# Graph attention over typed nodes, then a gated sixteen-expert feed-forward layer

A Trainium2 kernel in raw Bass, and a series of changes to it. Each change is traced through the code, then its result is given.

`prepare` sorts edges into records and builds the key and value table. `messages` then walks `NI` = 452 items of 512 edges through three rotating buffers, with peeled items around a hardware loop. For each item the Pool engine gathers rows, the Vector engine keeps a running maximum per node, head and direction and rescales the sums in `acc`, and the Activation and Tensor engines supply exponentials and products. `finish` adds the typed projection and normalises it, picks two of 16 experts per node, and runs every expert with weights in two alternating buffers and PSUM banks `psH` and `psE`. Order between engines comes from counted semaphores; on the Vector engine `Chain` increments one after an instruction and waits for it before the next, and `Tick` keeps a threshold in a register.

## The inputs

The reference program's inputs, by name, type and shape:

~~~text
x: float32 [3125, 256]
src: int32 [103125]
dst: int32 [103125]
edge_attr_5: float32 [103125, 5]
node_type_19: int32 [3125]
L0_gnn_Wk: float32 [19, 256, 192]
L0_gnn_bk: float32 [19, 192]
L0_gnn_Wq: float32 [19, 256, 192]
L0_gnn_bq: float32 [19, 192]
L0_gnn_Wv: float32 [19, 256, 192]
L0_gnn_bv: float32 [19, 192]
L0_gnn_Wa: float32 [19, 512, 256]
L0_gnn_ba: float32 [19, 256]
L0_gnn_gamma: float32 [19, 256]
L0_gnn_beta: float32 [19, 256]
L0_gnn_w_time: float32 [32]
L0_gnn_b_time: float32 [32]
L0_mix_wq: float32 [256, 256]
L0_mix_bq: float32 [256]
L0_mix_wk: float32 [256, 256]
L0_mix_bk: float32 [256]
L0_mix_wv: float32 [256, 256]
L0_mix_bv: float32 [256]
L0_mix_wo: float32 [256, 256]
L0_mix_bo: float32 [256]
L0_ffn_gate_w: float32 [256, 16]
L0_ffn_gate_b: float32 [16]
L0_ffn_w1: float32 [16, 256, 512]
L0_ffn_b1: float32 [16, 512]
L0_ffn_w2: float32 [16, 512, 256]
L0_ffn_b2: float32 [16, 256]
L0_ffn_gamma: float32 [256]
L0_ffn_beta: float32 [256]
~~~

## The kernel

This version passes the check below. Parts that the changes do not touch are left out, as marked.

~~~python
from contextlib import ExitStack, contextmanager
import numpy as np
import concourse.bass as bass
from concourse import mybir
F32 = mybir.dt.float32
BF16 = mybir.dt.bfloat16
I32 = mybir.dt.int32
ALU = mybir.AluOpType
ACT = mybir.ActivationFunctionType
AX = mybir.AxisListType
P = 128
N = 3125
D = 256
NB = (N + P - 1) // P
NP = NB * P
LAST = N - (NB - 1) * P
E = 103125
ET = (E + P - 1) // P
EP = ET * P
ELAST = E - (P - 1) * ET
TYPES = 19
TD = 32
PROJ = 192
HEADS = 4
DK = 56
VW = HEADS * DK
QKV = 2 * PROJ + DK
S = 4
ITEM = S * P
GUARD = ITEM
DIR_ROWS = EP + GUARD
DIRS = 2
REC = 5
NI = E // ITEM * DIRS + NB * DIRS
NI += (2 - NI) % 3
SLOTS = NB * DIRS
PAYW = HEADS * (DK + 1)
ACCW = PAYW + TD
TABLE_ROWS = NP + P
BIG = 1e30
MAGIC = 12582912.0
SCALE = 1.0 / float(np.sqrt(DK))
EPS = 1e-5
CHUNK = 13
EXPERTS = 16
FF = 512
MH = 8
MD = D // MH
class Chain:
    def __init__(self, eng, sem):
        self.eng, self.sem, self.n, self.term = eng, sem, 0, 0
    def __call__(self, ins):
        ins.then_inc(self.sem, 1)
        self.n += 1
        self.eng.wait_ge(self.sem, self.term + self.n)
    @contextmanager
    def loop(self, count, per):
        start = self.n
        with self.eng.Fori(0, count) as i:
            self.term = i * per
            yield i
            assert self.n - start == per, (self.n - start, per)
        self.n, self.term = start + per * count, 0
class Tick:
    def __init__(self, eng, sem, step, first, name):
        self.eng, self.sem, self.step = eng, sem, step
        self.reg = eng.alloc_register(name)
        eng.reg_mov(self.reg, first)
    def __call__(self, value=None):
        self.eng.wait_ge(self.sem, self.reg if value is None else value)
        self.eng.reg_add(self.reg, self.reg, self.step)
def bc(ap, axis, count):
    shape = list(ap.shape)
    shape.insert(axis, count)
    return ap.unsqueeze(axis).broadcast_to(shape)
def layer_norm(nc, link, act, src, sq, out, mean, var, std, s_var, s_std, turn):
    link(nc.vector.tensor_reduce(mean, src, AX.X, ALU.add))
    link(nc.vector.tensor_scalar(mean, mean, -1.0 / D, None, ALU.mult))
    link(nc.vector.tensor_tensor(out, src, bc(mean, 2, D), ALU.add))
    link(nc.vector.tensor_tensor(sq, out, out, ALU.mult))
    nc.vector.tensor_reduce(var, sq, AX.X, ALU.add).then_inc(s_var, 1)
    link.eng.wait_ge(s_std, turn)
    link(nc.vector.reciprocal(std, std))
    link(nc.vector.tensor_tensor(out, out, bc(std, 2, D), ALU.mult))
def build(nc, a, out):
    with ExitStack() as whole:
        def keep(name, shape, dt=F32):
            return whole.enter_context(nc.sbuf_tensor(name, shape, dt))
        rec_d = nc.dram_tensor("records", [DIRS * DIR_ROWS, REC], F32, kind="Internal").ap()
        kv_d = nc.dram_tensor("kv_table", [TABLE_ROWS, 2 * PROJ], F32, kind="Internal").ap()
        mix_d = nc.dram_tensor("mix_rows", [NP, D], F32, kind="Internal").ap()
        agg_d = nc.dram_tensor("agg_rows", [NP, D], F32, kind="Internal").ap()
# ... lines 93 to 98 left out
        with ExitStack() as edges:
            def hold(name, shape, dt=F32):
                return edges.enter_context(nc.sbuf_tensor(name, shape, dt))
# ... lines 102 to 111 left out
def prepare(nc, a, rec_d, kv_d, mix_d, consts, ident, identb, iota, qtab,
            item_blk, item_qblk, item_row, item_base, types, xn):
    with ExitStack() as ctx:
        def sb(name, shape, dt=F32):
            return ctx.enter_context(nc.sbuf_tensor(name, shape, dt))
        def ps(name, shape, dt=F32):
            return ctx.enter_context(nc.psum_tensor(name, shape, dt))
        def sem(name):
            return ctx.enter_context(nc.semaphore(name))
# ... lines 121 to 128 left out
        KB = NB + 1
# ... lines 130 to 145 left out
        WK = sb("WK", [P, 2, TYPES, QKV])
# ... lines 147 to 158 left out
        def carve(shape, rows=P):
            size = int(np.prod(shape))
            lo, place[0] = place[0], place[0] + size
            v = WK[:, :, :, :].rearrange("p a b c -> p (a b c)")[0:rows, lo:lo + size]
            names = "abc"[:len(shape)]
            return v.rearrange(f"p ({' '.join(names)}) -> p {' '.join(names)}", **dict(zip(names, shape)))
# ... lines 165 to 297 left out
                def fill(u, c, first):
                    if not first:
                        nscat[u]()
                    for n, v in cols:
                        nc.gpsimd.tensor_copy(stage[u][:, :, n], v[:, bass.ds(c * CHUNK, CHUNK)]).then_inc(s_copied, 1)
                    nc.gpsimd.tensor_copy(spos[u][:, :], pos[:, d, bass.ds(c * CHUNK, CHUNK)]).then_inc(s_copied, 1)
                    ncopy()
                    for t in range(CHUNK):
                        pool.indirect_dma_start(
                            out=rec_d, out_offset=bass.IndirectOffsetOnAxis(ap=spos[u][:, t:t + 1], axis=0),
                            in_=stage[u][:, t, :], in_offset=None).then_inc(s_scat[u], 16)
# ... lines 309 to 317 left out
        def _(act):
            act.wait_ge(s_attr, 32)
            at = WK[:, :, :, :].rearrange("p a b c -> p (a b c)")[:, 0:ET * 5].rearrange("p (t c) -> p c t", c=5)
            act.wait_ge(s_clear, 5)
            nc.scalar.activation(logs[:, :, :], at[:, 0:3, :], ACT.Ln, bias=1.0).then_inc(s_log, 1)
            act.wait_ge(s_var, 1)
            nc.scalar.activation(stat[:, 2, :], stat[:, 1, :], ACT.Sqrt, bias=consts[:, 0:1], scale=1.0 / D).then_inc(s_std, 1)
            turned = Tick(act, s_psT, 1, 1, "turned")
            with act.Fori(0, NB) as b:
                turned()
                nc.scalar.copy(xnT[:, :, bass.ds(b * P, P)], psT).then_inc(s_xT, 1)
            act.wait_ge(s_gout, 48)
            with act.Fori(0, NB) as b:
                act.wait_ge(s_mm, b * TYPES + TYPES)
                act.wait_ge(s_kvout, b * 16)
                lo = DK - TD
# ... lines 334 to 359 left out
        def _(dve):
# ... lines 361 to 436 left out
            with dve.Fori(0, NB) as b:
                dve.wait_ge(s_psT, b)
                nc.vector.tensor_copy(xs[:, :], xn[:, bass.ds(b, 1), :].rearrange("p b d -> p (b d)")).then_inc(s_xs, 1)
            def head_sum(dst, src):
                link(nc.vector.tensor_tensor(dst, src[..., 0:DK], src[..., DK:2 * DK], ALU.add))
                link(nc.vector.tensor_tensor(dst, dst, src[..., 2 * DK:3 * DK], ALU.add))
                link(nc.vector.tensor_tensor(dst[..., 0:PROJ - 3 * DK], dst[..., 0:PROJ - 3 * DK], src[..., 3 * DK:PROJ], ALU.add))
# ... lines 444 to 451 left out
            with dve.Fori(0, NB) as b:
# ... lines 453 to 455 left out
                for t in range(TYPES):
                    dve.wait_ge(s_mm, b * TYPES + max(t - 2, 0))
                    nc.vector.scalar_tensor_tensor(xm[t % 3][:, :, :], bc(types[:, cols], 1, 2), float(t), xnT[:, :, cols],
                                                   ALU.is_equal, ALU.mult).then_inc(s_mask, 1)
# ... lines 460 to 493 left out
        def _(pe):
# ... lines 495 to 500 left out
            with pe.Fori(0, NB) as b:
                pe.wait_ge(s_xs, b + 1)
                pe.wait_ge(s_xT, b)
                nc.tensor.transpose(psT[:, 0, :], xs[:, 0:P], ident[:, :])
                nc.tensor.transpose(psT[:, 1, :], xs[:, P:D], ident[:, :]).then_inc(s_psT, 1)
            pe.wait_ge(s_wsum, 1)
            pe.wait_ge(s_wqfree, 2)
# ... lines 508 to 553 left out
class Item:
    def __init__(self, c, i=None):
        self.c, self.i = c, i
        self.u = c % 3
        self.n = self.count()
        self.j = c // 3 if i is None else i + c // 3
    def exists(self):
        return self.i is not None or 0 <= self.c < NI
    def count(self, plus=0, times=1, gap=0):
        const = (self.c + plus) * times - gap
        return const if self.i is None else self.i * (3 * times) + const
def each_item(eng, body):
    for n in range(3):
        body(Item(n))
    with eng.Fori(0, NI // 3 - 1) as i:
        for u in range(3):
            body(Item(3 + u, i))
    for n in range(NI // 3 * 3, NI):
        body(Item(n))
def each_step(eng, body, link=None, per=0):
    def step(s):
        body(Item(s - 1), Item(s), Item(s + 1))
    step(-1)
    step(0)
    count = (NI - 2) // 3
    loop = link.loop(count, 3 * per) if link else eng.Fori(0, count)
    with loop as i:
        for k in range(3):
            body(*(Item(k + m, i) for m in range(3)))
    step(NI - 1)
    step(NI)
def wait(eng, sem, value):
    if not isinstance(value, int) or value > 0:
        eng.wait_ge(sem, value)
def messages(nc, a, rec_d, kv_d, agg_d, consts, ident, identb, iota, qtab,
             item_blk, item_qblk, item_row, item_base):
    with ExitStack() as ctx:
        def sb(name, shape, dt=F32):
            return ctx.enter_context(nc.sbuf_tensor(name, shape, dt))
        def ps(name, shape, dt=F32):
            return ctx.enter_context(nc.psum_tensor(name, shape, dt))
        def sem(name):
            return ctx.enter_context(nc.semaphore(name))
        def three(name, shape, dt=F32):
            return [sb(f"{name}{u}", shape, dt) for u in range(3)]
        ROW = TD + 2 * PROJ + TD
# ... lines 600 to 659 left out
        s_sum = sem("s_sum")
        s_out = sem("s_out2")
        block = ctx.enter_context(nc.Block())
        @block.sync
        def _(sp):
            sp.dma_start(wt[:, 0, :], a["L0_gnn_w_time"].rearrange("(o n) -> o n", o=1).broadcast_to([P, TD])).then_inc(s_wt, 16)
            sp.dma_start(wt[:, 1, :], a["L0_gnn_b_time"].rearrange("(o n) -> o n", o=1).broadcast_to([P, TD])).then_inc(s_wt, 16)
            def load(it):
                row = sp.value_load(item_row[0:1, bass.ds(it.n, 1)], min_val=0, max_val=DIRS * DIR_ROWS - ITEM)
                sp.lower_val(row * REC * 4)
                if it.i is not None:
                    sp.lower_val(it.count(-2, 2))
                wait(sp, s_oh, it.count(-2))
                wait(sp, s_ph, it.count(-2, 2))
                sp.dma_start(rec[it.u][:, :, :].rearrange("p s c -> p (s c)"),
                             rec_d[bass.ds(row, ITEM), :].rearrange("(p s) c -> p (s c)", p=P)).then_inc(s_rec[it.u], 16)
            each_item(sp, load)
            sp.wait_ge(s_sum, 2)
            sp.dma_start(agg_d.rearrange("(b p) d -> p b d", p=P), acc[:, 0:NB, 0:D]).then_inc(s_out, 16)
            sp.wait_ge(s_out, 16)
        @block.gpsimd
        def _(pool):
            have_rec = [Tick(pool, s_rec[u], 16, 16, f"have_rec{u}") for u in range(3)]
            have_idx = Tick(pool, s_idx, 1, 1, "have_idx")
            kv_free = Tick(pool, s_pay, 1, 1, "kv_free")
            def gather(it):
                u = it.u
                if it.i is not None or it.c >= 3:
                    kv_free(it.count(-2) if it.i is None else None)
                have_rec[u](it.j * 16 + 16 if it.i is None else None)
                nc.gpsimd.tensor_copy(idx[u][:, :], rec[u][:, :, 1]).then_inc(s_idx, 1)
                have_idx(it.c + 1 if it.i is None else None)
                for j in range(S):
                    pool.indirect_dma_start(out=kv[u][:, j, TD:TD + 2 * PROJ], out_offset=None, in_=kv_d,
                                            in_offset=bass.IndirectOffsetOnAxis(ap=idx[u][:, j:j + 1], axis=0)).then_inc(s_kv[u], 16)
                if it.i is None and it.c == 0:
                    pool.wait_ge(s_set, 1)
                wait(pool, s_fr, it.count(-2))
                nc.gpsimd.tensor_tensor(ph[u][:, :, :, :], bc(rec[u][:, :, 2:5], 3, TD),
                                        bc(bc(wt[:, 0, :], 1, 3), 1, S), ALU.mult).then_inc(s_ph, 1)
                pool.wait_ge(s_ph, it.count(1, 2, 1))
                nc.gpsimd.tensor_tensor(ph[u][:, :, :, :].rearrange("p s e d -> p (s e) d"), ph[u][:, :, :, :].rearrange("p s e d -> p (s e) d"),
                                        bc(wt[:, 1, :], 1, 3 * S), ALU.add).then_inc(s_ph, 1)
            each_item(pool, gather)
        @block.scalar
        def _(act):
            act.wait_ge(s_set, 1)
            def step(last, it, nxt):
                if last.exists():
                    u = last.u
# ... lines 710 to 716 left out
                if nxt.exists():
# ... lines 718 to 720 left out
                    act.wait_ge(s_oh, nxt.n + 1)
                    wait(act, s_b[HEADS - 1], nxt.count(-2))
                    nc.scalar.activation(noh[u][:, :, :], oh[u][:, :, :], ACT.Identity, bias=consts[:, 2:3], scale=BIG).then_inc(s_noh, 1)
                    act.wait_ge(s_ot, nxt.n + 1)
                    wait(act, s_mg, nxt.count(-2))
                    nc.scalar.copy(oht[u][:, :, :], psOT[:, :, :]).then_inc(s_oht, 1)
                    act.wait_ge(s_fr, nxt.n + 1)
                    wait(act, s_pay, nxt.count(-2))
                    wait(act, s_agg, nxt.count(-2))
                    turn = -6.283185
                    kv_ends = kv[u][:, :, :]
# ... lines 732 to 735 left out
                if it.exists():
                    act.wait_ge(s_m, it.n + 1)
                    nc.scalar.activation(alpha[it.u][:, :], dm[it.u][:, :], ACT.Exp).then_inc(s_alpha, 1)
            each_step(act, step)
        @block.vector
        def _(dve):
# ... lines 742 to 750 left out
            link(nc.vector.tensor_scalar(wt[:, 1, :], wt[:, 1, :], turn, 0.25, ALU.mult, ALU.add))
            nc.vector.memset(top[:, :], 0.0).then_inc(s_set, 1)
            def step(last, it, nxt):
                if last.exists():
# ... lines 755 to 774 left out
                if nxt.exists():
                    u = nxt.u
                    dve.wait_ge(s_rec[u], nxt.j * 16 + 16)
                    link(nc.vector.tensor_scalar(centre[:, :], rec[u][:, :, 0], item_base[:, bass.ds(nxt.n, 1)], None, ALU.subtract))
                    wait(dve, s_agg, nxt.count(-2))
                    nc.vector.tensor_tensor(oh[u][:, :, :], bc(iota[:, :], 1, S), bc(centre[:, :], 2, P), ALU.is_equal).then_inc(s_oh, 1)
                    dve.wait_ge(s_whole, nxt.n + 1)
                    nc.vector.scalar_tensor_tensor(fr[u][:, :, :, :], fr[u][:, :, :, :], -MAGIC, ph[u][:, :, :, :], ALU.add, ALU.subtract).then_inc(s_fr, 1)
                if it.exists():
                    u = it.u
                    slot = dve.value_load(item_blk[0:1, bass.ds(it.n, 1)], min_val=0, max_val=SLOTS - 1)
                    for h in range(HEADS):
                        dve.wait_ge(s_b[h], it.n + 1)
                        ins = nc.vector.tensor_reduce(top[:, h:h + 1], psB[h][:, :, :].rearrange("p s n -> p (s n)"), AX.X, ALU.max)
                    link(ins)
                    m = mstate[:, bass.ds(slot, 1), :].rearrange("p b h -> p (b h)")
                    link(nc.vector.tensor_tensor(mnew[u][:, :], m, top[:, :], ALU.max))
                    link(nc.vector.tensor_tensor(dm[u][:, :], m, mnew[u][:, :], ALU.subtract))
                    link(nc.vector.tensor_tensor(m, m, top[:, :], ALU.max))
                    nc.vector.tensor_scalar(top[:, :], top[:, :], 0.0, None, ALU.mult).then_inc(s_m, 1)
                if last.exists():
                    u = last.u
                    slot = dve.value_load(item_blk[0:1, bass.ds(last.n, 1)], min_val=0, max_val=SLOTS - 1)
                    dve.wait_ge(s_alpha, last.n + 1)
                    wait(dve, s_acc, last.n)
                    row = acc[:, bass.ds(slot, 1), :].rearrange("p b w -> p (b w)")
                    heads = row[:, 0:PAYW].rearrange("p (h d) -> p h d", h=HEADS)
                    link(nc.vector.tensor_tensor(heads, heads, bc(alpha[u][:, :], 2, DK + 1), ALU.mult))
                    dve.wait_ge(s_agg, last.n + 1)
                    nc.vector.tensor_tensor(row, row, psA[:, 0:ACCW], ALU.add).then_inc(s_acc, 1)
            each_step(dve, step, link, 10)
            dve.wait_ge(s_acc, NI)
            heads = acc[:, :, 0:PAYW].rearrange("p b (h d) -> p b h d", h=HEADS)
            link(nc.vector.tensor_scalar(den[:, :, :], heads[:, :, :, 0], 1e-16, None, ALU.add))
            link(nc.vector.reciprocal(den[:, :, :], den[:, :, :]))
            link(nc.vector.tensor_tensor(heads[:, :, :, 1:DK + 1], heads[:, :, :, 1:DK + 1], bc(den[:, :, :], 3, DK), ALU.mult))
            link(nc.vector.tensor_tensor(heads[:, 0:NB, :, 1:DK + 1], heads[:, 0:NB, :, 1:DK + 1], heads[:, NB:SLOTS, :, 1:DK + 1], ALU.add))
# ... lines 812 to 817 left out
        def _(pe):
            def step(last, it, nxt):
                if it.exists():
                    u = it.u
# ... lines 822 to 861 left out
def finish(nc, a, agg_d, mix_d, consts, ident, types, xn, out):
    with ExitStack() as ctx:
        def sb(name, shape, dt=F32):
            return ctx.enter_context(nc.sbuf_tensor(name, shape, dt))
        def ps(name, shape, dt=F32):
            return ctx.enter_context(nc.psum_tensor(name, shape, dt))
        def sem(name):
            return ctx.enter_context(nc.semaphore(name))
        BC = 5
        HALF = BC * P // 2
        CH = NB // BC
        FC = FF // P
        x1 = sb("x1", [P, NB, D])
        mix = sb("mix", [P, NB, D])
        WA = sb("WA", [P, 2, TYPES, D])
# ... lines 877 to 896 left out
        G = sb("G", [P, NB, EXPERTS])
# ... lines 898 to 902 left out
        GT = sb("GT", [EXPERTS, P])
        w1 = [sb(f"w1_{i}", [P, 2, FF]) for i in range(2)]
        w2 = [sb(f"w2_{i}", [P, FC, D]) for i in range(2)]
        h = [sb(f"h{i}", [P, FC, 2, HALF]) for i in range(2)]
        gamma = sb("gamma", [P, D])
        beta = sb("beta", [P, D])
        psT = ps("psT3", [P, 4, P])[:, 0:2, :]
        psY = ps("psY", [P, 512])
        psW = ps("psW", [P, 512])
        psH = [ps(f"psH{i}", [P, 512]) for i in range(3)] + [psW]
        psE = [ps(f"psE{i}", [P, 512]) for i in range(2)]
        names = ("s_x s_mixl s_wa s_rows s_wsum s_iota s_dve3 s_aggT s_aggTs s_mask s_mm s_var s_std s_stage s_blk "
                 "s_tT s_tTs s_lg s_lgs s_g s_gT s_gTs s_gb s_gbs s_small s_h s_hs s_e s_es s_final s_out s_ones s_bn").split()
        q = {n: sem(n + "_f") for n in names}
        s_agg = [sem(f"s_agg_f{i}") for i in range(2)]
        s_ww = [sem(f"s_ww_f{i}") for i in range(2)]
        s_raw = [sem(f"s_raw_f{i}") for i in range(2)]
        block = ctx.enter_context(nc.Block())
        @block.sync
        def _(sp):
# ... lines 923 to 926 left out
            for n, w in enumerate(("ba", "gamma", "beta")):
                sp.dma_start(rows[:, n, :], a["L0_gnn_" + w]).then_inc(q["s_rows"], 16)
            sp.wait_ge(q["s_ones"], 1)
            sp.dma_start(x1[:, 0:NB - 1, :], a["x"][0:(NB - 1) * P, :].rearrange("(b p) d -> p b d", p=P)).then_inc(q["s_x"], 16)
            sp.dma_start(x1[0:LAST, NB - 1, :], a["x"][(NB - 1) * P:N, :]).then_inc(q["s_x"], 16)
            sp.dma_start(mix[:, :, :], mix_d.rearrange("(b p) d -> p b d", p=P)).then_inc(q["s_mixl"], 16)
            sp.dma_start(gw[:, :, :], a["L0_ffn_gate_w"].rearrange("(c p) e -> p c e", p=P)).then_inc(q["s_small"], 16)
            sp.dma_start(gb[:, :], a["L0_ffn_gate_b"].rearrange("(o e) -> o e", o=1)).then_inc(q["s_small"], 16)
            sp.dma_start(b1[:, :, :], a["L0_ffn_b1"].rearrange("e (c p) -> p e c", p=P), allow_slow_non_contiguous=True).then_inc(q["s_small"], 16)
            sp.dma_start(b2[:, :], a["L0_ffn_b2"]).then_inc(q["s_small"], 16)
            sp.dma_start(gamma[:, :], a["L0_ffn_gamma"].rearrange("(o e) -> o e", o=1).broadcast_to([P, D])).then_inc(q["s_small"], 16)
            sp.dma_start(beta[:, :], a["L0_ffn_beta"].rearrange("(o e) -> o e", o=1).broadcast_to([P, D])).then_inc(q["s_small"], 16)
            sp.wait_ge(q["s_wsum"], 1)
            sp.dma_start(raw[:, :, :], wa[:, D + P:2 * D, :].rearrange("t i o -> i t o")).then_inc(s_raw[1], 16)
            def load_agg(i, b, used):
                sp.lower_val(b * P * D * 4)
                wait(sp, q["s_aggT"], used)
                sp.dma_start(agg[i][:, :], agg_d[bass.ds(b * P, P), :]).then_inc(s_agg[i], 16)
            load_agg(0, 0, 0)
            with sp.Fori(0, NB // 2) as b:
                load_agg(1, b * 2 + 1, b * 2)
                load_agg(0, b * 2 + 2, b * 2 + 1)
            def load_expert(i, e):
                sp.dma_start(w1[i][:, :, :], a["L0_ffn_w1"][bass.ds(e, 1), :, :].rearrange("o (c p) f -> p (o c) f", p=P)).then_inc(s_ww[i], 16)
                sp.dma_start(w2[i][:, :, :], a["L0_ffn_w2"][bass.ds(e, 1), :, :].rearrange("o (c p) f -> p (o c) f", p=P)).then_inc(s_ww[i], 16)
            load_expert(0, 0)
            load_expert(1, 1)
            with sp.Fori(0, EXPERTS // 2 - 1) as g:
                for i in range(2):
                    e = g * 2 + (2 + i)
                    sp.lower_val(e * D * FF * 4)
                    sp.wait_ge(q["s_e"], g * (2 * NB) + (1 + i) * NB)
                    load_expert(i, e)
            sp.wait_ge(q["s_final"], 1)
            sp.dma_start(out[0:(NB - 1) * P, :].rearrange("(b p) d -> p b d", p=P), x1[:, 0:NB - 1, :]).then_inc(q["s_out"], 16)
            sp.dma_start(out[(NB - 1) * P:N, :], x1[0:LAST, NB - 1, :]).then_inc(q["s_out"], 16)
            sp.wait_ge(q["s_out"], 32)
        @block.gpsimd
        def _(pool):
            nc.gpsimd.iota(pidx_i[:, :], pattern=[[0, 1]], base=0, channel_multiplier=1).then_inc(q["s_iota"], 1)
            nc.gpsimd.iota(ex_i[:, :], pattern=[[1, EXPERTS]], base=0, channel_multiplier=0).then_inc(q["s_iota"], 1)
        @block.scalar
        def _(act):
            with act.Fori(0, NB) as b:
                act.wait_ge(q["s_aggT"], b + 1)
                act.wait_ge(q["s_mask"], b * (TYPES + 1))
                nc.scalar.copy(aggT[:, :, :], psT).then_inc(q["s_aggTs"], 1)
                act.wait_ge(q["s_var"], b + 1)
                nc.scalar.activation(std1[:, :], mv[:, 1:2], ACT.Sqrt, bias=consts[:, 0:1]).then_inc(q["s_std"], 1)
            act.wait_ge(q["s_var"], NB + 1)
            nc.scalar.activation(stat[:, 2, :], stat[:, 1, :], ACT.Sqrt, bias=consts[:, 0:1], scale=1.0 / D).then_inc(q["s_std"], 1)
            turned = Tick(act, q["s_tT"], 1, 1, "turned2")
            with act.Fori(0, NB) as b:
                turned()
                nc.scalar.copy(x2T[:, :, bass.ds(b * P, P)], psT).then_inc(q["s_tTs"], 1)
            act.wait_ge(q["s_g"], 1)
            nc.scalar.activation(gs[:, 3, :], gs[:, 2, :], ACT.Exp).then_inc(q["s_g"], 1)
            with act.Fori(0, NB) as b:
                act.wait_ge(q["s_gT"], b + 1)
                nc.scalar.copy(GT[:, :], psY[0:EXPERTS, 0:P]).then_inc(q["s_gTs"], 1)
            hidden = Tick(act, q["s_h"], 1, 1, "hidden")
            with act.Fori(0, EXPERTS // 2) as g:
                for k in range(2 * CH):
                    n = g * (2 * CH) + k
                    for m in range(FC * 2):
                        hidden()
                        nc.scalar.activation(h[k % 2][:, m // 2, m % 2, :], psH[m % 4][:, 0:HALF], ACT.Relu,
                                             bias=b1[:, bass.ds(g * 2 + k // CH, 1), m // 2]).then_inc(q["s_hs"], 1)
            act.wait_ge(q["s_var"], NB + 2)
            nc.scalar.activation(stat[:, 2, :], stat[:, 1, :], ACT.Sqrt, bias=consts[:, 0:1], scale=1.0 / D).then_inc(q["s_std"], 1)
        @block.vector
        def _(dve):
            link = Chain(dve, q["s_dve3"])
            link(nc.vector.memset(ones1[:, :], 1.0))
            nc.vector.memset(x1[:, NB - 1, :], 0.0).then_inc(q["s_ones"], 1)
            dve.wait_ge(q["s_iota"], 2)
            nc.vector.tensor_copy(pidx[:, :], pidx_i[:, :])
            nc.vector.tensor_copy(ex[:, :], ex_i[:, :])
            dve.wait_ge(q["s_wa"], 32)
            for kc in range(2):
                dve.wait_ge(s_raw[kc], 16)
                nc.vector.tensor_tensor(WA[:, kc, :, :], WA[:, kc, :, :], raw[:, :, :], ALU.add).then_inc(q["s_wsum"], 1)
            dve.wait_ge(q["s_x"], 32)
            dve.wait_ge(q["s_mixl"], 16)
            link(nc.vector.tensor_tensor(x1[:, :, :], x1[:, :, :], mix[:, :, :], ALU.add))
            have_bn = Tick(dve, q["s_bn"], 1, 1, "have_bn")
            with link.loop(NB, 5) as b:
                cols = bass.ds(b * P, P)
                dve.wait_ge(q["s_mm"], b * TYPES)
                nc.vector.tensor_scalar(one_t[:, :], types[0:TYPES, cols], pidx[0:TYPES, :], None, ALU.is_equal).then_inc(q["s_mask"], 1)
                dve.wait_ge(q["s_aggTs"], b + 1)
                for t in range(TYPES):
                    dve.wait_ge(q["s_mm"], b * TYPES + max(t - 2, 0))
                    nc.vector.scalar_tensor_tensor(xm[t % 3][:, :, :], bc(types[:, cols], 1, 2), float(t), aggT[:, :, :],
                                                   ALU.is_equal, ALU.mult).then_inc(q["s_mask"], 1)
                dve.wait_ge(q["s_mm"], b * TYPES + TYPES)
                link(nc.vector.tensor_tensor(y[:, :], psY[:, 0:D], xn[:, bass.ds(b, 1), :].rearrange("p b d -> p (b d)"), ALU.add))
                nc.vector.bn_stats(bn[:, :], y[:, :]).then_inc(q["s_bn"], 1)
                have_bn()
                nc.vector.bn_aggr(mv[:, :], bn[:, :]).then_inc(q["s_var"], 1)
                dve.wait_ge(q["s_std"], b + 1)
                link(nc.vector.reciprocal(std1[:, :], std1[:, :]))
                link(nc.vector.tensor_scalar(y[:, :], y[:, :], mv[:, 0:1], std1[:, :], ALU.subtract, ALU.mult))
                link(nc.vector.tensor_tensor(y[:, :], y[:, :], psW[:, 0:D], ALU.mult))
                link(nc.vector.tensor_tensor(y[:, :], y[:, :], psW[:, D:2 * D], ALU.add))
# ... lines 1032 to 1036 left out
            with dve.Fori(0, NB) as b:
                dve.wait_ge(q["s_tT"], b)
                nc.vector.tensor_copy(y[:, :], xn[:, bass.ds(b, 1), :].rearrange("p b d -> p (b d)")).then_inc(q["s_stage"], 1)
            dve.wait_ge(q["s_lg"], 1)
            link(nc.vector.tensor_copy(lg[:, :, :], psH[0][:, 0:NB * EXPERTS].rearrange("p (b e) -> p b e", e=EXPERTS)))
            exb = bc(ex[:, :], 1, NB)
            def first_best(src, best, number, hot):
                link(nc.vector.tensor_reduce(best, src, AX.X, ALU.max))
                link(nc.vector.tensor_tensor(t1[:, :, :], src, bc(best, 2, EXPERTS), ALU.is_equal))
                link(nc.vector.tensor_scalar(t1[:, :, :], t1[:, :, :], -100.0, 100.0, ALU.mult, ALU.add))
                link(nc.vector.tensor_tensor(t1[:, :, :], t1[:, :, :], exb, ALU.add))
                link(nc.vector.tensor_reduce(number, t1[:, :, :], AX.X, ALU.min))
                link(nc.vector.tensor_tensor(hot, exb, bc(number, 2, EXPERTS), ALU.is_equal))
            first_best(lg[:, :, :], gs[:, 0, :], gs[:, 1, :], G[:, :, :])
            link(nc.vector.scalar_tensor_tensor(l2[:, :, :], G[:, :, :], -BIG, lg[:, :, :], ALU.mult, ALU.add))
            first_best(l2[:, :, :], gs[:, 4, :], gs[:, 5, :], lg[:, :, :])
            nc.vector.tensor_tensor(gs[:, 2, :], gs[:, 4, :], gs[:, 0, :], ALU.subtract).then_inc(q["s_g"], 1)
            dve.wait_ge(q["s_g"], 2)
            link(nc.vector.tensor_scalar(gs[:, 6, :], gs[:, 3, :], 1.0, None, ALU.add))
            link(nc.vector.reciprocal(gs[:, 6, :], gs[:, 6, :]))
# ... lines 1057 to 1060 left out
            with link.loop(NB, 1) as b:
                dve.wait_ge(q["s_gT"], b)
                nc.vector.tensor_copy(t1[:, 0, :], G[:, bass.ds(b, 1), :].rearrange("p b e -> p (b e)")).then_inc(q["s_stage"], 1)
                dve.wait_ge(q["s_gb"], b + 1)
                link(nc.vector.tensor_tensor(mix[:, bass.ds(b, 1), :].rearrange("p b d -> p (b d)"), psW[:, 0:D],
                                             xn[:, bass.ds(b, 1), :].rearrange("p b d -> p (b d)"), ALU.add))
                nc.vector.memset(y[:, 0:1], 0.0).then_inc(q["s_gbs"], 1)
            with dve.Fori(0, EXPERTS // 2) as g:
                for k in range(2 * CH):
                    n = g * (2 * CH) + k
                    for b in range(BC):
                        m = k * BC + b
                        blk = (k % CH) * BC + b
                        dve.wait_ge(q["s_es"], n * BC + b)
                        dve.wait_ge(q["s_e"], n * BC + b + 1)
                        nc.vector.scalar_tensor_tensor(mix[:, blk, :], psE[m % 2][:, 0:D], G[:, blk, bass.ds(g * 2 + k // CH, 1)],
                                                       mix[:, blk, :], ALU.mult, ALU.add).then_inc(q["s_es"], 1)
            dve.wait_ge(q["s_es"], EXPERTS * NB)
            layer_norm(nc, link, None, mix[:, :, :], xn[:, :, :], mix[:, :, :], stat[:, 0, :], stat[:, 1, :], stat[:, 2, :],
                       q["s_var"], q["s_std"], NB + 2)
            link(nc.vector.tensor_tensor(mix[:, :, :], mix[:, :, :], bc(gamma[:, :], 1, NB), ALU.mult))
            link(nc.vector.tensor_tensor(mix[:, :, :], mix[:, :, :], bc(beta[:, :], 1, NB), ALU.add))
            nc.vector.tensor_tensor(x1[:, :, :], x1[:, :, :], mix[:, :, :], ALU.add).then_inc(q["s_final"], 1)
        @block.tensor
        def _(pe):
# ... lines 1086 to 1104 left out
            with pe.Fori(0, NB) as b:
                pe.wait_ge(q["s_stage"], b + 1)
                pe.wait_ge(q["s_tTs"], b)
                nc.tensor.transpose(psT[:, 0, :], y[:, 0:P], ident[:, :])
                nc.tensor.transpose(psT[:, 1, :], y[:, P:D], ident[:, :]).then_inc(q["s_tT"], 1)
            pe.wait_ge(q["s_tTs"], NB)
            pe.wait_ge(q["s_small"], 96)
            for b in range(NB):
                o = psH[0][:, b * EXPERTS:(b + 1) * EXPERTS]
                for c in range(2):
                    nc.tensor.matmul(o, x2T[:, c, b * P:b * P + P], gw[:, c, :], start=c == 0, stop=False)
                mm = nc.tensor.matmul(o, ones1[:, :], gb[:, :], start=False, stop=True)
            mm.then_inc(q["s_lg"], 1)
            with pe.Fori(0, NB) as b:
                pe.wait_ge(q["s_stage"], b + NB + 1)
                pe.wait_ge(q["s_gTs"], b)
                nc.tensor.transpose(psY[0:EXPERTS, 0:P], t1[:, 0, :], ident[:, :]).then_inc(q["s_gT"], 1)
                pe.wait_ge(q["s_gTs"], b + 1)
                pe.wait_ge(q["s_gbs"], b)
                nc.tensor.matmul(psW[:, 0:D], GT[:, :], b2[:, :], start=True, stop=True).then_inc(q["s_gb"], 1)
            pe.wait_ge(q["s_gbs"], NB)
            with pe.Fori(0, EXPERTS // 2) as g:
                for k in range(2 * CH):
                    n = g * (2 * CH) + k
                    i, c = k // CH, k % CH
                    if c == 0:
                        pe.wait_ge(s_ww[i], g * 32 + 32)
                    for m in range(FC * 2):
                        f, half = m // 2, m % 2
                        pe.wait_ge(q["s_hs"], g * (2 * CH * FC * 2) + max(k * FC * 2 + m - 3, 0))
                        lo = c * BC * P + half * HALF
                        for kc in range(2):
                            mm = nc.tensor.matmul(psH[m % 4][:, 0:HALF], w1[i][:, kc, f * P:f * P + P], x2T[:, kc, lo:lo + HALF], start=kc == 0, stop=kc == 1)
                        mm.then_inc(q["s_h"], 1)
                    pe.wait_ge(q["s_hs"], n * (FC * 2) + FC * 2)
                    for b in range(BC):
                        m = k * BC + b
                        pe.wait_ge(q["s_es"], g * (2 * CH * BC) + max(m - 1, 0))
                        rows_h = h[k % 2][:, :, :, :].rearrange("p c a n -> p c (a n)")
                        for f in range(FC):
                            mm = nc.tensor.matmul(psE[m % 2][:, 0:D], rows_h[:, f, b * P:b * P + P], w2[i][:, f, :], start=f == 0, stop=f == FC - 1)
                        mm.then_inc(q["s_e"], 1)
_INS = ("x", "src", "dst", "edge_attr_5", "node_type_19",
        "L0_gnn_Wk", "L0_gnn_bk", "L0_gnn_Wq", "L0_gnn_bq", "L0_gnn_Wv", "L0_gnn_bv", "L0_gnn_Wa", "L0_gnn_ba",
# ... lines 1149 to 1151 left out
def kernel(**inputs):
# ... lines 1153 to 1158 left out
    for name in _INS:
        v = _np.ascontiguousarray(inputs[name])
        arrays[f"in_{name}_dram"] = v
        args[name] = nc.dram_tensor(f"in_{name}_dram", v.shape, _mybir.dt.from_np(v.dtype), kind="ExternalInput").ap()
    out = nc.dram_tensor("out_0_dram", (N, D), F32, kind="ExternalOutput").ap()
# ... lines 1164 to 1167 left out
~~~

## The check

Each version is built for the chip and then run in the instruction-level simulator with its race detector on. The run must end, and the outputs must be finite and agree with the reference within bounds. A version can fail by a data race (a PSUM bank conflict among them), a semaphore race, a deadlock, NaN or inf, wrong values, a read of memory that it has not written, or a refusal by the build. The simulator fills memory that was never written with NaN and refuses most reads of bytes that still belong to an earlier tile.

## Change 1, to the kernel above

~~~diff
--- before.py
+++ after.py
@@ -790,7 +790,7 @@
                     m = mstate[:, bass.ds(slot, 1), :].rearrange("p b h -> p (b h)")
                     link(nc.vector.tensor_tensor(mnew[u][:, :], m, top[:, :], ALU.max))
                     link(nc.vector.tensor_tensor(dm[u][:, :], m, mnew[u][:, :], ALU.subtract))
-                    link(nc.vector.tensor_tensor(m, m, top[:, :], ALU.max))
+                    link(nc.vector.tensor_copy(m, mnew[u][:, :]))
                     nc.vector.tensor_scalar(top[:, :], top[:, :], 0.0, None, ALU.mult).then_inc(s_m, 1)
                 if last.exists():
                     u = last.u
@@ -989,7 +989,7 @@
                 for k in range(2 * CH):
                     n = g * (2 * CH) + k
                     for m in range(FC * 2):
-                        hidden()
+                        act.wait_ge(q["s_h"], n * (FC * 2) + m + 1)
                         nc.scalar.activation(h[k % 2][:, m // 2, m % 2, :], psH[m % 4][:, 0:HALF], ACT.Relu,
                                              bias=b1[:, bass.ds(g * 2 + k // CH, 1), m // 2]).then_inc(q["s_hs"], 1)
             act.wait_ge(q["s_var"], NB + 2)
@@ -1009,8 +1009,7 @@
             dve.wait_ge(q["s_x"], 32)
             dve.wait_ge(q["s_mixl"], 16)
             link(nc.vector.tensor_tensor(x1[:, :, :], x1[:, :, :], mix[:, :, :], ALU.add))
-            have_bn = Tick(dve, q["s_bn"], 1, 1, "have_bn")
-            with link.loop(NB, 5) as b:
+            with link.loop(NB, 6) as b:
                 cols = bass.ds(b * P, P)
                 dve.wait_ge(q["s_mm"], b * TYPES)
                 nc.vector.tensor_scalar(one_t[:, :], types[0:TYPES, cols], pidx[0:TYPES, :], None, ALU.is_equal).then_inc(q["s_mask"], 1)
@@ -1021,8 +1020,7 @@
                                                    ALU.is_equal, ALU.mult).then_inc(q["s_mask"], 1)
                 dve.wait_ge(q["s_mm"], b * TYPES + TYPES)
                 link(nc.vector.tensor_tensor(y[:, :], psY[:, 0:D], xn[:, bass.ds(b, 1), :].rearrange("p b d -> p (b d)"), ALU.add))
-                nc.vector.bn_stats(bn[:, :], y[:, :]).then_inc(q["s_bn"], 1)
-                have_bn()
+                link(nc.vector.bn_stats(bn[:, :], y[:, :]))
                 nc.vector.bn_aggr(mv[:, :], bn[:, :]).then_inc(q["s_var"], 1)
                 dve.wait_ge(q["s_std"], b + 1)
                 link(nc.vector.reciprocal(std1[:, :], std1[:, :]))
@@ -1131,7 +1129,7 @@
                         pe.wait_ge(s_ww[i], g * 32 + 32)
                     for m in range(FC * 2):
                         f, half = m // 2, m % 2
-                        pe.wait_ge(q["s_hs"], g * (2 * CH * FC * 2) + max(k * FC * 2 + m - 3, 0))
+                        pe.wait_ge(q["s_hs"], n * (FC * 2) + (m - 3 if k or m > 2 else 0))
                         lo = c * BC * P + half * HALF
                         for kc in range(2):
                             mm = nc.tensor.matmul(psH[m % 4][:, 0:HALF], w1[i][:, kc, f * P:f * P + P], x2T[:, kc, lo:lo + HALF], start=kc == 0, stop=kc == 1)
@@ -1139,7 +1137,7 @@
                     pe.wait_ge(q["s_hs"], n * (FC * 2) + FC * 2)
                     for b in range(BC):
                         m = k * BC + b
-                        pe.wait_ge(q["s_es"], g * (2 * CH * BC) + max(m - 1, 0))
+                        pe.wait_ge(q["s_es"], n * BC + (b - 1 if m else 0))
                         rows_h = h[k % 2][:, :, :, :].rearrange("p c a n -> p c (a n)")
                         for f in range(FC):
                             mm = nc.tensor.matmul(psE[m % 2][:, 0:D], rows_h[:, f, b * P:b * P + P], w2[i][:, f, :], start=f == 0, stop=f == FC - 1)
~~~

The running maximum is now copied from `mnew`, `bn_stats` is counted by `link` instead of `s_bn`, and several waits on `s_h`, `s_hs` and `s_es` are rewritten as expressions of `n`. Two things are to be checked: whether the loop's `link` calls number six per pass, and whether each rewritten threshold equals the count that frees or fills its `psH` or `psE` buffer.

In the `NB` loop the printed `link` calls are the add into `y`, `reciprocal`, and three more on `y`: five, the number that `link.loop(NB, 5)` enforced through its assert. `link(nc.vector.bn_stats(bn[:, :], y[:, :]))` makes six, and `link.loop(NB, 6)` sets `term` to `i * 6`. The wait inside `link` now stands between `bn_stats` and `bn_aggr`, so `bn` is written before it is read.

`FC * 2` is 8. Matmul pair 8n + m raises `s_h` to 8n + m + 1, the count awaited before its bank is read. `psH[m % 4]` was last read four activations earlier, so 8n + m - 3 on `s_hs` frees it. With `k` = 0 and `m` at most 2 the wait is 8n, which is zero or was already awaited after the preceding chunk. `psE[m % 2]` was last read two products earlier, so 5n + b - 1 on `s_es` frees it; at `m` = 0 the wait covers all earlier products.

`mnew[u]` already holds max(`m`, `top`), and the subtraction's read of `m` is linked before the copy.

Verdict: it passes the check.

Result: the version passed the check.

## Change 2, on top of change 1

~~~diff
--- before.py
+++ after.py
@@ -66,8 +66,8 @@
         self.eng, self.sem, self.step = eng, sem, step
         self.reg = eng.alloc_register(name)
         eng.reg_mov(self.reg, first)
-    def __call__(self, value=None):
-        self.eng.wait_ge(self.sem, self.reg if value is None else value)
+    def __call__(self):
+        self.eng.wait_ge(self.sem, self.reg)
         self.eng.reg_add(self.reg, self.reg, self.step)
 def bc(ap, axis, count):
     shape = list(ap.shape)
@@ -322,9 +322,8 @@
             nc.scalar.activation(logs[:, :, :], at[:, 0:3, :], ACT.Ln, bias=1.0).then_inc(s_log, 1)
             act.wait_ge(s_var, 1)
             nc.scalar.activation(stat[:, 2, :], stat[:, 1, :], ACT.Sqrt, bias=consts[:, 0:1], scale=1.0 / D).then_inc(s_std, 1)
-            turned = Tick(act, s_psT, 1, 1, "turned")
             with act.Fori(0, NB) as b:
-                turned()
+                act.wait_ge(s_psT, b + 1)
                 nc.scalar.copy(xnT[:, :, bass.ds(b * P, P)], psT).then_inc(s_xT, 1)
             act.wait_ge(s_gout, 48)
             with act.Fori(0, NB) as b:
@@ -667,8 +666,6 @@
             def load(it):
                 row = sp.value_load(item_row[0:1, bass.ds(it.n, 1)], min_val=0, max_val=DIRS * DIR_ROWS - ITEM)
                 sp.lower_val(row * REC * 4)
-                if it.i is not None:
-                    sp.lower_val(it.count(-2, 2))
                 wait(sp, s_oh, it.count(-2))
                 wait(sp, s_ph, it.count(-2, 2))
                 sp.dma_start(rec[it.u][:, :, :].rearrange("p s c -> p (s c)"),
@@ -685,10 +682,10 @@
             def gather(it):
                 u = it.u
                 if it.i is not None or it.c >= 3:
-                    kv_free(it.count(-2) if it.i is None else None)
-                have_rec[u](it.j * 16 + 16 if it.i is None else None)
+                    kv_free()
+                have_rec[u]()
                 nc.gpsimd.tensor_copy(idx[u][:, :], rec[u][:, :, 1]).then_inc(s_idx, 1)
-                have_idx(it.c + 1 if it.i is None else None)
+                have_idx()
                 for j in range(S):
                     pool.indirect_dma_start(out=kv[u][:, j, TD:TD + 2 * PROJ], out_offset=None, in_=kv_d,
                                             in_offset=bass.IndirectOffsetOnAxis(ap=idx[u][:, j:j + 1], axis=0)).then_inc(s_kv[u], 16)
@@ -912,7 +909,7 @@
         psH = [ps(f"psH{i}", [P, 512]) for i in range(3)] + [psW]
         psE = [ps(f"psE{i}", [P, 512]) for i in range(2)]
         names = ("s_x s_mixl s_wa s_rows s_wsum s_iota s_dve3 s_aggT s_aggTs s_mask s_mm s_var s_std s_stage s_blk "
-                 "s_tT s_tTs s_lg s_lgs s_g s_gT s_gTs s_gb s_gbs s_small s_h s_hs s_e s_es s_final s_out s_ones s_bn").split()
+                 "s_tT s_tTs s_lg s_lgs s_g s_gT s_gTs s_gb s_gbs s_small s_h s_hs s_e s_es s_final s_out s_ones s_x2T").split()
         q = {n: sem(n + "_f") for n in names}
         s_agg = [sem(f"s_agg_f{i}") for i in range(2)]
         s_ww = [sem(f"s_ww_f{i}") for i in range(2)]
@@ -975,16 +972,14 @@
                 nc.scalar.activation(std1[:, :], mv[:, 1:2], ACT.Sqrt, bias=consts[:, 0:1]).then_inc(q["s_std"], 1)
             act.wait_ge(q["s_var"], NB + 1)
             nc.scalar.activation(stat[:, 2, :], stat[:, 1, :], ACT.Sqrt, bias=consts[:, 0:1], scale=1.0 / D).then_inc(q["s_std"], 1)
-            turned = Tick(act, q["s_tT"], 1, 1, "turned2")
             with act.Fori(0, NB) as b:
-                turned()
+                act.wait_ge(q["s_tT"], b + 1)
                 nc.scalar.copy(x2T[:, :, bass.ds(b * P, P)], psT).then_inc(q["s_tTs"], 1)
             act.wait_ge(q["s_g"], 1)
             nc.scalar.activation(gs[:, 3, :], gs[:, 2, :], ACT.Exp).then_inc(q["s_g"], 1)
             with act.Fori(0, NB) as b:
                 act.wait_ge(q["s_gT"], b + 1)
                 nc.scalar.copy(GT[:, :], psY[0:EXPERTS, 0:P]).then_inc(q["s_gTs"], 1)
-            hidden = Tick(act, q["s_h"], 1, 1, "hidden")
             with act.Fori(0, EXPERTS // 2) as g:
                 for k in range(2 * CH):
                     n = g * (2 * CH) + k
@@ -1129,7 +1124,7 @@
                         pe.wait_ge(s_ww[i], g * 32 + 32)
                     for m in range(FC * 2):
                         f, half = m // 2, m % 2
-                        pe.wait_ge(q["s_hs"], n * (FC * 2) + (m - 3 if k or m > 2 else 0))
+                        pe.wait_ge(q["s_hs"], g * (2 * CH * FC * 2) + max(k * FC * 2 + m - 3, 0))
                         lo = c * BC * P + half * HALF
                         for kc in range(2):
                             mm = nc.tensor.matmul(psH[m % 4][:, 0:HALF], w1[i][:, kc, f * P:f * P + P], x2T[:, kc, lo:lo + HALF], start=kc == 0, stop=kc == 1)
@@ -1137,7 +1132,7 @@
                     pe.wait_ge(q["s_hs"], n * (FC * 2) + FC * 2)
                     for b in range(BC):
                         m = k * BC + b
-                        pe.wait_ge(q["s_es"], n * BC + (b - 1 if m else 0))
+                        pe.wait_ge(q["s_es"], g * (2 * CH * BC) + max(m - 1, 0))
                         rows_h = h[k % 2][:, :, :, :].rearrange("p c a n -> p c (a n)")
                         for f in range(FC):
                             mm = nc.tensor.matmul(psE[m % 2][:, 0:D], rows_h[:, f, b * P:b * P + P], w2[i][:, f, :], start=f == 0, stop=f == FC - 1)
~~~

`Tick` loses its optional value, two Activation loops wait on computed counts, one `lower_val` call and the `hidden` register go, and two tensor-engine waits are respelled. Two things are to be checked: whether the `kv_free`, `have_rec` and `have_idx` registers hold the right count at every peeled and looped item, and whether `load` still gets correct `s_oh` and `s_ph` thresholds without that `lower_val`.

`reg_add` runs on every call, so each register counts its calls. `have_idx` starts at 1 and is called once per item, holding n + 1 at item n. `have_rec[u]` starts at 16 with step 16, and item n makes call n // 3, giving `it.j * 16 + 16`. `kv_free` starts at 1 and is first called at item 3, so it holds n - 2. The loop makes 149 trips over items 3 to 449. At tail item 450 the registers hold 451, 16 + 150 · 16 = 2416 and 1 + 447 = 448, which are c + 1, 150 · 16 + 16 and c - 2.

In `load`, the value returned by the removed `lower_val` is not used. `wait(sp, s_ph, it.count(-2, 2))` still receives its own expression, just as `wait(sp, s_oh, it.count(-2))` does with no lowering call. Pool raises `s_ph` twice per item and Vector raises `s_oh` once, so 2(n - 2) and n - 2 mean that item n - 3 has finished with `rec[u]`.

The Activation loops wait for transpose b + 1, and the Tensor waits keep their values in another spelling.

Verdict: it passes the check.

Result: the version passed the check.

## Change 3, to the kernel above

~~~diff
--- before.py
+++ after.py
@@ -789,8 +789,8 @@
                     link(ins)
                     m = mstate[:, bass.ds(slot, 1), :].rearrange("p b h -> p (b h)")
                     link(nc.vector.tensor_tensor(mnew[u][:, :], m, top[:, :], ALU.max))
-                    link(nc.vector.tensor_tensor(dm[u][:, :], m, mnew[u][:, :], ALU.subtract))
-                    link(nc.vector.tensor_tensor(m, m, top[:, :], ALU.max))
+                    nc.vector.tensor_tensor(dm[u][:, :], m, mnew[u][:, :], ALU.subtract)
+                    link(nc.vector.tensor_copy(m, mnew[u][:, :]))
                     nc.vector.tensor_scalar(top[:, :], top[:, :], 0.0, None, ALU.mult).then_inc(s_m, 1)
                 if last.exists():
                     u = last.u
@@ -802,7 +802,7 @@
                     link(nc.vector.tensor_tensor(heads, heads, bc(alpha[u][:, :], 2, DK + 1), ALU.mult))
                     dve.wait_ge(s_agg, last.n + 1)
                     nc.vector.tensor_tensor(row, row, psA[:, 0:ACCW], ALU.add).then_inc(s_acc, 1)
-            each_step(dve, step, link, 10)
+            each_step(dve, step, link, 9)
             dve.wait_ge(s_acc, NI)
             heads = acc[:, :, 0:PAYW].rearrange("p b (h d) -> p b h d", h=HEADS)
             link(nc.vector.tensor_scalar(den[:, :, :], heads[:, :, :, 0], 1e-16, None, ALU.add))
~~~

The subtraction into `dm` is issued without `link`, the running maximum is copied from `mnew`, and the count per step becomes 9. Two things are to be checked: whether the read of `m` by the subtraction is ordered before the copy that overwrites `m`, and whether `s_m` reaches the Activation engine only after `dm` is written.

`link` increments the chain semaphore on an instruction and then waits for that increment. The call that fills `mnew[u]` goes through it, so the subtraction starts with `m` and `mnew[u]` settled. The subtraction reads `m`, a slot of `mstate`, and carries no increment. The next instruction, `link(nc.vector.tensor_copy(m, mnew[u][:, :]))`, overwrites the same slot. Between the two stands no wait, and the newest count seen is the one for the `mnew` write, an instruction before the read. The overwrite of `mstate` is therefore unordered against the subtraction's read, and the race detector refuses it. The Trainium skill's Vector page measures stale data for a same-engine read after a write; it reports no such harm for a write after a read, so the rule broken here is the check's.

`s_m` rises on the `tensor_scalar` over `top`, issued after the copy's increment was awaited. The kernel already takes such an increment to cover earlier Vector work: of four `tensor_reduce` calls into `top`, only the last is linked. The step meets its fault at the copy, before `s_m` matters.

Verdict: it fails with a data race.

Result: the version failed with a data race.

~~~text
RaceCondition: Single-core race (core 0)
WRITE(mstate) without proper synchronization with prior op READ(mstate) which is DVE instruction #1430, but this WRITE is only synchronized with DVE instructions through #1429.
Prior Instruction I-2882 : DVE TensorTensor wait:S[s_dve2]>=9 out=[dt.float32@dm0_set:[[4, 128], [1, 4]]] in=[dt.float32@mstate_set:R[DVE_tmp_2879][[200, 128], [1, 4]], dt.float32@mnew0_set:[[4, 128], [1, 4]]] op=AluOpType.subtract 
Current Instruction I-2883 : DVE TensorCopy out=[dt.float32@mstate_set:R[DVE_tmp_2879][[200, 128], [1, 4]]] in=[dt.float32@mnew0_set:[[4, 128], [1, 4]]]  update:S[s_dve2]++1
~~~
